# Top-k threshold search bookkeeping on the Vector engine, TensorE filler matmuls around the search rounds, and placement of the expert-input transposes

A Trainium2 kernel in raw Bass, reviewed for correctness before it was run.

## The reference

~~~python
import numpy as np
import jax
import jax.numpy as jnp
def _softmax(x, axis=-1):
    return jax.nn.softmax(x, axis=axis)
def _gelu(x):
    return jax.nn.gelu(x, approximate=True)
def _silu(x):
    return jax.nn.silu(x)
def _sigmoid(x):
    return jax.nn.sigmoid(x)
def _layernorm(x, axis=-1, eps=1e-05):
    m = jnp.mean(x, axis=axis, keepdims=True)
    v = jnp.var(x, axis=axis, keepdims=True)
    return (x - m) / jnp.sqrt(v + eps)
def _scatter_add(tgt, idx, src, axis=0):
    return tgt.at[idx].add(src)
def _segment_sum(src, seg, n):
    return jax.ops.segment_sum(src, seg, n)
kernel_name = 'mk_seq_preln_d1_jaxref_r8_8492e7'
def setup_inputs(seed: int=0):
    np.random.seed(seed)
    _w = jnp.asarray
    def _L0_attn_setup():
        import jax, jax.numpy as jnp
        import numpy as np
        from jax import lax
        NUM_LEVELS = 2
        NUM_HEADS = 16
        LN_EPS = 1e-05
        ATTN_EPS = 1e-06
        def dwconv(x, filt):
            C = x.shape[-1]
            return lax.conv_general_dilated(x, filt[:, None, :], window_strides=(1,), padding='SAME', dimension_numbers=('NWC', 'WIO', 'NWC'), feature_group_count=C)
        def linear_attention(x, num_heads):
            B, N, C = x.shape
            d = C // num_heads
            h = x.reshape(B, N, num_heads, d)
            q = jax.nn.elu(h) + 1.0
            k = q
            v = h
            kv = jnp.einsum('bnhd,bnhe->bhde', k, v)
            z = k.sum(axis=1)
            num = jnp.einsum('bnhd,bhde->bnhe', q, kv)
            den = jnp.einsum('bnhd,bhd->bnh', q, z)[..., None] + ATTN_EPS
            return (num / den).reshape(B, N, C)
        def layer_norm(x, gamma, beta):
            mu = jnp.mean(x, axis=-1, keepdims=True)
            var = jnp.mean(jnp.square(x - mu), axis=-1, keepdims=True)
            return (x - mu) * lax.rsqrt(var + LN_EPS) * gamma + beta
        key = jax.random.key(seed)
        ks = jax.random.split(key, 7)
        B, S, C, K = (8, 512, 128, 4)
        x = jax.random.normal(ks[0], (B, S, C), dtype=jnp.float32)
        scale = 1.0 / np.sqrt(K)
        h_filter = jax.random.normal(ks[1], (K, C), dtype=jnp.float32) * scale
        g_filter = jax.random.normal(ks[2], (K, C), dtype=jnp.float32) * scale
        h_synth = jax.random.normal(ks[3], (K, C), dtype=jnp.float32) * scale
        g_synth = jax.random.normal(ks[4], (K, C), dtype=jnp.float32) * scale
        norm_gamma = jnp.ones((C,), dtype=jnp.float32)
        norm_beta = jnp.zeros((C,), dtype=jnp.float32)
        return {'x': x, 'h_filter': h_filter, 'g_filter': g_filter, 'h_synth': h_synth, 'g_synth': g_synth, 'norm_gamma': norm_gamma, 'norm_beta': norm_beta}
    _L0_attn_in = _L0_attn_setup()
    def _L0_ffn_setup():
        import jax, jax.numpy as jnp
        import numpy as np
        import math
        E = 16
        TOP_K = 2
        D = 128
        F = 512
        SH = 256
        key = jax.random.key(seed)
        ks = jax.random.split(key, 10)
        s = lambda k, shape, fan: jax.random.normal(k, shape, jnp.float32) / np.sqrt(fan)
        return {'x': jax.random.normal(ks[0], (32, 32, D), jnp.float32), 'gate_w': s(ks[1], (E, D), D), 'up_w': s(ks[2], (E, F, D), D), 'up_b': s(ks[3], (E, F), D), 'gw': s(ks[4], (E, F, D), D), 'gb': s(ks[5], (E, F), D), 'down_w': s(ks[6], (E, D, F), F), 'down_b': s(ks[7], (E, D), F), 'sh_gate_w': s(ks[8], (SH, D), D), 'sh_up_w': s(ks[9], (SH, D), D), 'sh_down_w': s(jax.random.fold_in(key, 11), (D, SH), SH)}
    _L0_ffn_in = _L0_ffn_setup()
    _d = {'L0_attn_x': _L0_attn_in['x'], 'L0_attn_h_filter': _L0_attn_in['h_filter'], 'L0_attn_g_filter': _L0_attn_in['g_filter'], 'L0_attn_h_synth': _L0_attn_in['h_synth'], 'L0_attn_g_synth': _L0_attn_in['g_synth'], 'L0_attn_norm_gamma': _L0_attn_in['norm_gamma'], 'L0_attn_norm_beta': _L0_attn_in['norm_beta'], 'L0_ffn_gate_w': _L0_ffn_in['gate_w'], 'L0_ffn_up_w': _L0_ffn_in['up_w'], 'L0_ffn_up_b': _L0_ffn_in['up_b'], 'L0_ffn_gw': _L0_ffn_in['gw'], 'L0_ffn_gb': _L0_ffn_in['gb'], 'L0_ffn_down_w': _L0_ffn_in['down_w'], 'L0_ffn_down_b': _L0_ffn_in['down_b'], 'L0_ffn_sh_gate_w': _L0_ffn_in['sh_gate_w'], 'L0_ffn_sh_up_w': _L0_ffn_in['sh_up_w'], 'L0_ffn_sh_down_w': _L0_ffn_in['sh_down_w']}
    _x0 = _d['L0_attn_x']
    _d['L0_attn_x'] = jax.random.normal(jax.random.fold_in(jax.random.key(seed), 1), (2, 1024, 128), dtype=_x0.dtype)
    del _x0
    return _d
def reference(L0_attn_x, L0_attn_h_filter, L0_attn_g_filter, L0_attn_h_synth, L0_attn_g_synth, L0_attn_norm_gamma, L0_attn_norm_beta, L0_ffn_gate_w, L0_ffn_up_w, L0_ffn_up_b, L0_ffn_gw, L0_ffn_gb, L0_ffn_down_w, L0_ffn_down_b, L0_ffn_sh_gate_w, L0_ffn_sh_up_w, L0_ffn_sh_down_w):
    def _L0_attn_ref(x, h_filter, g_filter, h_synth, g_synth, norm_gamma, norm_beta):
        import jax, jax.numpy as jnp
        import numpy as np
        from jax import lax
        NUM_LEVELS = 2
        NUM_HEADS = 16
        LN_EPS = 1e-05
        ATTN_EPS = 1e-06
        def dwconv(x, filt):
            C = x.shape[-1]
            return lax.conv_general_dilated(x, filt[:, None, :], window_strides=(1,), padding='SAME', dimension_numbers=('NWC', 'WIO', 'NWC'), feature_group_count=C)
        def linear_attention(x, num_heads):
            B, N, C = x.shape
            d = C // num_heads
            h = x.reshape(B, N, num_heads, d)
            q = jax.nn.elu(h) + 1.0
            k = q
            v = h
            kv = jnp.einsum('bnhd,bnhe->bhde', k, v)
            z = k.sum(axis=1)
            num = jnp.einsum('bnhd,bhde->bnhe', q, kv)
            den = jnp.einsum('bnhd,bhd->bnh', q, z)[..., None] + ATTN_EPS
            return (num / den).reshape(B, N, C)
        def layer_norm(x, gamma, beta):
            mu = jnp.mean(x, axis=-1, keepdims=True)
            var = jnp.mean(jnp.square(x - mu), axis=-1, keepdims=True)
            return (x - mu) * lax.rsqrt(var + LN_EPS) * gamma + beta
        low = x
        highs = []
        lens = []
        for _ in range(NUM_LEVELS):
            lens.append(low.shape[1])
            l = dwconv(low, h_filter)[:, ::2]
            h = dwconv(low, g_filter)[:, ::2]
            highs.append(h)
            low = l
        low = linear_attention(low, NUM_HEADS)
        for h, L in zip(reversed(highs), reversed(lens)):
            up_l = jnp.repeat(low, 2, axis=1)[:, :L]
            up_h = jnp.repeat(h, 2, axis=1)[:, :L]
            low = dwconv(up_l, h_synth) + dwconv(up_h, g_synth)
        return layer_norm(x + low, norm_gamma, norm_beta)
    def _L0_ffn_ref(x, gate_w, up_w, up_b, gw, gb, down_w, down_b, sh_gate_w, sh_up_w, sh_down_w):
        import jax, jax.numpy as jnp
        import numpy as np
        import math
        E = 16
        TOP_K = 2
        D = 128
        F = 512
        SH = 256
        B, S, Dm = x.shape
        h = x.reshape(-1, Dm)
        T = h.shape[0]
        scores = jax.nn.sigmoid(h @ gate_w.T)
        cap = math.ceil(T / E * TOP_K)
        topk_score, topk_ids = jax.lax.top_k(scores.T, cap)
        xin = h[topk_ids]
        up = jnp.einsum('ecd,efd->ecf', xin, up_w) + up_b[:, None, :]
        g = jnp.einsum('ecd,efd->ecf', xin, gw) + gb[:, None, :]
        eo = jax.nn.silu(g) * up
        eo = jnp.einsum('ecf,edf->ecd', eo, down_w) + down_b[:, None, :]
        flat = (eo * topk_score[..., None]).reshape(-1, Dm)
        out = jnp.zeros_like(h).at[topk_ids.reshape(-1)].add(flat)
        out = out.reshape(B, S, Dm)
        shared = jax.nn.silu(jnp.einsum('bsd,fd->bsf', x, sh_gate_w)) * jnp.einsum('bsd,fd->bsf', x, sh_up_w)
        shared = jnp.einsum('bsf,df->bsd', shared, sh_down_w)
        return out + shared
    x = L0_attn_x
    x = x + _L0_attn_ref(_layernorm(x, axis=-1), L0_attn_h_filter, L0_attn_g_filter, L0_attn_h_synth, L0_attn_g_synth, L0_attn_norm_gamma, L0_attn_norm_beta)
    x = x + _L0_ffn_ref(_layernorm(x, axis=-1), L0_ffn_gate_w, L0_ffn_up_w, L0_ffn_up_b, L0_ffn_gw, L0_ffn_gb, L0_ffn_down_w, L0_ffn_down_b, L0_ffn_sh_gate_w, L0_ffn_sh_up_w, L0_ffn_sh_down_w)
    return x
_drawn_inputs = setup_inputs
def setup_inputs(seed=0):
    import zlib
    import numpy as np
    out = dict(_drawn_inputs(seed))
    spreads = {'L0_attn_norm_gamma': (1.0, 0.2), 'L0_attn_norm_beta': (0.0, 0.1)}
    factors = {}
    for name, (base, spread) in spreads.items():
        noise = np.random.default_rng([zlib.crc32(name.encode()), seed]).standard_normal(out[name].shape)
        drawn = base * np.exp(spread * noise) if base else spread * noise
        out[name] = jnp.asarray(drawn.astype(out[name].dtype))
    for name, factor in factors.items():
        out[name] = (out[name] * factor).astype(out[name].dtype)
    return out
~~~

## The kernel before

This version passed the check below.

Parts that the change does not touch are left out, as marked.

~~~python
from contextlib import ExitStack
import concourse.bass as bass
from concourse import mybir
ALU = mybir.AluOpType
ACT = mybir.ActivationFunctionType
AX = mybir.AxisListType
F32 = mybir.dt.float32
F16 = mybir.dt.float16
BF16 = mybir.dt.bfloat16
I32 = mybir.dt.int32
U32 = mybir.dt.uint32
U16 = mybir.dt.uint16
P = 128
LN_EPS = 1e-5
ATTN_EPS = 1e-6
HEAD = 8
def wavelet_attention_moe(nc, x, packed, weights, shared, down_b, out):
    NB, SEQ, C = x.shape
    TOK = NB * SEQ
    E, _, KINDS, FT, _ = weights.shape
    SHT = shared.shape[1] // KINDS
    CAP = -(-TOK * 2 // E)
    BLK = TOK // 256
    BPB = BLK // NB
    NT = TOK // P
    N1, N2 = SEQ // 2, SEQ // 4
    ROW = C + E
    GBUF = 7
    CH = CAP // P
    BITS = 30
    AHEAD = 13
    BETWEEN = (2, 2, 2, 2, 2, 2, 1, 1, 1, 1, 1, 1, 1, 0, 0, 0)
    LOW = 14
    HI = 16
    h_rows = nc.dram_tensor("h_rows", [TOK, ROW], F32)
    ctx = ExitStack()
    with ctx:
        ctx.enter_context(nc.allow_low_precision(reason="exact integers"))
        def sb(name, shape, dt=F32):
            return ctx.enter_context(nc.sbuf_tensor(name, shape, dt))
        def sem(name):
            return ctx.enter_context(nc.semaphore(name))
        bank = [ctx.enter_context(nc.psum_tensor(f"bank{i}", [P, 512], F32)) for i in range(8)]
# ... lines 44 to 75 left out
        at = [0]
        def carve(n, base=None):
            if base is not None:
                at[0] = base
# ... lines 80 to 112 left out
        SGB = 1024 // CAP
        sgate_e = sgate[:, :, :].rearrange("p t n -> p (t n)").rearrange("p (s n) -> p s n", n=CAP)
        UP_BANKS = [bank[i] for i in (0, 1, 2, 6, 7)]
# ... lines 116 to 231 left out
        PHASE = ((1, 0), (0, 1), (1, 1), (0, 2))
        TAPS = (((0, 0), (1, 1), (2, 2)), ((3, 1), (4, 2)))
# ... lines 234 to 236 left out
        NORMS = [("x", 0), ("x", 1), ("t", 0), ("t", 1), ("x1", 0), ("t", 2), ("x1", 1), ("t", 3), ("x1", 2), ("x1", 3)]
# ... lines 238 to 242 left out
        LAST = NT // 4 - 1
# ... lines 244 to 249 left out
        ROUNDS = [b for b in range(BITS - LOW - 2, -1, -2)] + [b for b in range(LOW - 2, -1, -2)]
        PERIOD = 5
        EVEN_BANK = (bank[4], bank[7])
        ROUNDS_HIGH = (BITS - LOW) // 2
# ... lines 254 to 289 left out
        def _(pool):
            step = [0]
            def link(ins):
                step[0] += 1
                ins.then_inc(s_pool, 1)
                pool.wait_ge(s_pool, step[0])
            link(pool.memset(ident[:, :], 0.0))
            pool.affine_select(out=ident[:, :], in_=ident[:, :], compare_op=ALU.not_equal, fill=1.0, base=0,
# ... lines 298 to 341 left out
            for n in range(LAST):
                for t in range(SHT):
# ... lines 344 to 347 left out
                    for k in range(0, 512, P):
                        last = pool.tensor_tensor(sh_hid[:, n % 2, t, k:k + P], sh_up[:, t, k:k + P], sgate[:, t, k:k + P],
                                                  ALU.mult)
                    last.then_inc(s_shhid, 1)
                if n:
                    shared_add(n - 1)
            shared_add(LAST - 1)
            def gather(e, c):
                g, k = divmod(e, 8)
                if e % 8 == 0 and c == 0:
                    pool.wait_ge(s_rows, g + 1)
                if e >= GBUF and c == 0:
                    pool.wait_ge(s_eo, CH * (e - GBUF + 1))
                pool.indirect_dma_start(out=gath[:, e % GBUF, c, :], out_offset=None, in_=h_rows[:, :],
                                        in_offset=bass.IndirectOffsetOnAxis(ap=rows[:, g, c, k:k + 1], axis=0),
                                        ).then_inc(s_gath[e % GBUF], 16)
            def scatter(e):
                g, k = divmod(e, 8)
                if e == 0:
                    pool.wait_ge(s_store, 16 * (NT // 4))
                else:
                    pool.wait_ge(s_scat, 16 * CH * e)
                for c in range(CH):
                    pool.wait_ge(s_eo, CH * e + c + 1)
                    pool.indirect_dma_start(out=out_rows, in_=eo[:, e % 2, c, :], in_offset=None,
                                            out_offset=bass.IndirectOffsetOnAxis(ap=rows[:, g, c, k:k + 1], axis=0),
                                            compute_op=ALU.add).then_inc(s_scat, 16)
# ... lines 375 to 389 left out
        def _(act):
# ... lines 391 to 394 left out
            def norm_tiles(those, dst, src):
                for i in those:
                    last = act.activation(dst(i), src(i), ACT.Identity, bias=shift[:, i:i + 1],
                                          scale=rstd[:, i:i + 1])
                return last
            def norm_x(b):
                act.wait_ge(s_shift, b + 1)
# ... lines 402 to 469 left out
            def count_third(r):
                act.wait_ge(s_cand, r + 1)
                act.activation(below[:, :], keys_of(r), ACT.Sign, bias=search[:, 4:5], scale=-1.0,
                               accum_out=cnt[:, 2:3]).then_inc(s_cnta, 1)
            def keep_shared(n, part):
                t, kind = divmod(part, 2)
                if kind:
                    act.wait_ge(s_shu, SHT * n + t + 1)
                    act.copy(sh_up[:, t, :], bank[2 + t][:, :]).then_inc(s_shupe, 1)
                    return
                if n:
                    act.wait_ge(s_shhid, SHT * (n - 1) + t + 1)
                act.wait_ge(s_shg, SHT * n + t + 1)
                act.activation(sgate[:, t, :], bank[t][:, :], ACT.Silu).then_inc(s_shsil, 1)
            def keep_part(r):
                n, part = divmod(r, PERIOD)
                if part < 4:
                    keep_shared(n, part)
                elif n:
                    keep_down(n - 1)
# ... lines 490 to 496 left out
            keep_down(LAST - 1)
            for part in (0, 2):
                keep_shared(LAST, part)
            for q in range(E * FT):
                e, j = divmod(q, FT)
# ... lines 502 to 504 left out
                act.activation(sgate_e[:, q % SGB, :], up_bank(q)[:, CAP:2 * CAP], ACT.Silu,
                               bias=biasT[:, 1, j, e:e + 1]).then_inc(s_sil, 1)
                if j == 2 and e > 0:
                    weigh(act, e - 1)
            weigh(act, E - 1)
        @block.vector
        def _(dve):
            step = [0]
            def link(ins):
                step[0] += 1
                ins.then_inc(s_dve, 1)
                dve.wait_ge(s_dve, step[0])
            def row_stats(n, src):
                w = norm_tiles_of(n)
                for i in range(w.start, w.stop):
                    if n <= NB and i % 4 == 0:
                        dve.wait_ge(s_x[i // 4], 16)
                    last = dve.bn_stats(stats[:, i, :], src(i))
# ... lines 523 to 525 left out
                link(last)
                dve.tensor_scalar(var_eps[:, w], mean_var[:, w, 1], LN_EPS, None, ALU.add).then_inc(s_stats, 1)
            def norm_shift(n):
                w = norm_tiles_of(n)
                dve.wait_ge(s_rstd, n)
                dve.scalar_tensor_tensor(shift[:, w], mean_var[:, w, 0], -1.0, rstd[:, w], ALU.mult, ALU.mult).then_inc(s_shift, 1)
            def norm_tiles(those, dst, src):
                for i in those:
                    last = dve.tensor_scalar(dst(i), src(i), rstd[:, i:i + 1], shift[:, i:i + 1], ALU.mult, ALU.add)
                return last
            dve.wait_ge(s_ident, 1)
            dve.tensor_reduce(pick[:, :], ident[:, :].rearrange("p (a e) -> p e a", e=8), AX.X, ALU.add)
            dve.tensor_scalar(centre[:, :], ident[:, :], -1.0 / C, None, ALU.add).then_inc(s_centre, 1)
            tok = lambda i: x_tok[:, i, :]
            row_stats(1, tok)
# ... lines 541 to 550 left out
            for b in range(NB):
                dve.wait_ge(s_xp, 2 * b + 2)
                dst = l1p[:, b, 1:N1 + 1]
                for k, (r, o) in enumerate(PHASE):
                    src = xp[:, r, b, o:o + N1]
                    if k == 0:
                        ins = dve.tensor_scalar(dst, src, taps[:, 0:1], None, ALU.mult)
                    else:
                        ins = dve.scalar_tensor_tensor(dst, src, taps[:, k:k + 1], dst, ALU.mult, ALU.add)
                    if k < 3:
                        link(ins)
                ins.then_inc(s_l1, 1)
            dve.wait_ge(s_l1, NB)
            def level2(dst, t0, k):
                src = l1p[:, :, k:k + N1:2]
                if k == 0:
                    return dve.tensor_scalar(dst, src, taps[:, t0:t0 + 1], None, ALU.mult)
                return dve.scalar_tensor_tensor(dst, src, taps[:, t0 + k:t0 + k + 1], dst, ALU.mult, ALU.add)
            def add_beta(g):
                dve.tensor_tensor(x_tok[:, group(g), :], x_tok[:, group(g), :],
                                  beta_bc.unsqueeze(1).to_broadcast([P, 4, C]), ALU.add)
            def high1(k):
                r, o = PHASE[k]
                dst, src = h1p[:, 1, 1:N1 + 1], xp[:, r, 1, o:o + N1]
                if k == 0:
                    return dve.tensor_scalar(dst, src, taps[:, 4:5], None, ALU.mult)
                return dve.scalar_tensor_tensor(dst, src, taps[:, 4 + k:5 + k], dst, ALU.mult, ALU.add)
            low2 = l2f[:, :].rearrange("p (b n) -> p b n", b=NB)
            high2 = h2p[:, :, 1:N2 + 1]
# ... lines 580 to 582 left out
            dve.wait_ge(s_l2, 1)
            link(dve.tensor_scalar(qf[:, :], l2f[:, :], 0.0, None, ALU.max))
            dve.wait_ge(s_exp, 1)
            dve.scalar_tensor_tensor(qf[:, :], expf[:, :], 1.0, qf[:, :], ALU.min, ALU.add).then_inc(s_q, 1)
# ... lines 587 to 593 left out
            for b in range(NB):
                dve.tensor_scalar(kvz[:, b, C:], same8[:, 0:P:HEAD], kv[:, b, C:C + 1], None, ALU.mult)
            dve.tensor_tensor(kvz[:, :, 0:C], kv[:, :, 0:C],
                              same8[:, :].unsqueeze(1).to_broadcast([P, NB, P]), ALU.mult).then_inc(s_kvm, 1)
            link(high1(1))
            link(high1(2))
            dve.wait_ge(s_nd, 1)
            nd = [bank[6 + b][:, 0:2 * (C + 16)].rearrange("p (t c) -> p t c", t=2) for b in range(NB)]
            dve.tensor_scalar(rden[:, 0, :, :], nd[0][:, :, C:], ATTN_EPS, None, ALU.add)
            link(dve.tensor_scalar(rden[:, 1, :, :], nd[1][:, :, C:], ATTN_EPS, None, ALU.add))
            link(dve.reciprocal(rden[:, :, :, :], rden[:, :, :, :]))
            for b in range(NB):
                dve.tensor_tensor(attn_tok[:, b, :, :].rearrange("p t (h d) -> p t h d", d=HEAD),
                                  nd[b][:, :, 0:C].rearrange("p t (h d) -> p t h d", d=HEAD),
                                  rden[:, b, :, :].unsqueeze(3).to_broadcast([P, N2 // P, C // HEAD, HEAD]),
                                  ALU.mult).then_inc(s_attn, 1)
            high1(3).then_inc(s_h1v, 1)
            dve.wait_ge(s_xna, NB)
# ... lines 612 to 614 left out
            for b in range(NB):
# ... lines 616 to 620 left out
                for k, o in TAPS[0]:
                    ins = dve.scalar_tensor_tensor(dst, ap_[:, b, o:o + N2], tap_sum(0, k),
                                                   dst if k else EVEN_BANK[b][:, 0:N2], ALU.mult, ALU.add)
                    if k < 2:
                        link(ins)
                ins.then_inc(s_r1v, 1)
            def x1_t(i):
                return x1[:, i, :]
            def stats_of_sum(g):
                dve.wait_ge(s_up1, g + 1)
                row_stats(norm_no("t", g), psum_t)
            def block_out(g):
                dve.wait_ge(s_aff, g + 1)
                link(dve.tensor_tensor(x1[:, group(g), :], x1[:, group(g), :],
                                       gamma_bc.unsqueeze(1).to_broadcast([P, 4, C]), ALU.mult))
                dve.tensor_tensor(x1[:, group(g), :], x1[:, group(g), :], x_tok[:, group(g), :], ALU.add).then_inc(s_x1b, 1)
            def stats_of_x1(g):
# ... lines 638 to 641 left out
            norm_shift(norm_no("t", 0))
            for g in range(LAST + 1):
                if g < LAST:
                    stats_of_sum(g + 1)
                if g == 0:
                    add_beta(3)
                block_out(g)
                if g:
                    norm_shift(norm_no("x1", g - 1))
                if g < LAST:
                    norm_shift(norm_no("t", g + 1))
                stats_of_x1(g)
            norm_shift(norm_no("x1", LAST))
            dve.wait_ge(s_logit, 1)
            dve.tensor_tensor(logits[:, :].rearrange("p (r e k) -> p r e k", r=2, e=E),
                              bank[4][:, 0:256].rearrange("p (r e k) -> p r e k", r=2, e=E),
                              rstd[:, :].rearrange("p (k r) -> p r k", r=2).unsqueeze(2).to_broadcast([P, 2, E, BLK]),
                              ALU.mult).then_inc(s_scaled, 1)
            dve.wait_ge(s_score, 1)
            high, low1, both = (key[:, k, :] for k in range(3))
            link(dve.tensor_scalar(bits[:, 0, :], score2[:, :].bitcast(I32), LOW, None, ALU.arith_shift_right))
            dve.tensor_copy(high, bits[:, 0, :])
            thr, reached, cand, base, ktab, found = (search[:, a:b] for a, b in ((0, 1), (1, 2), (2, 5), (5, 8), (8, 11),
                                                                                 (14, 15)))
            dve.memset(thr, -0.5)
            for k in range(3):
                dve.memset(ktab[:, k:k + 1], float(k + 1))
                last = dve.memset(cand[:, k:k + 1], float((k + 1) << ROUNDS[0]) - 0.5)
            last.then_inc(s_cand, 1)
            dve.wait_ge(s_cand, 1)
            keys = high
            for r, bit in enumerate(ROUNDS):
                for k in range(2):
                    last = dve.tensor_scalar(junk[:, k, :], keys, cand[:, k:k + 1], 0.0, ALU.is_ge, ALU.add,
                                             accum_out=cnt[:, k:k + 1])
                last.then_inc(s_cnt, 1)
                if r == 0:
                    link(dve.tensor_scalar(bits[:, 1, :], score2[:, :].bitcast(I32), (1 << LOW) - 1, None, ALU.bitwise_and))
                    dve.tensor_scalar(low1, bits[:, 1, :], 1.0, None, ALU.add)
                if bit:
                    dve.wait_ge(s_dve, step[0])
                    if r < NT - 4:
                        last = norm_tiles([4 + r], lambda i: hrow[:, i, 0:C], x1_t)
                        if r % 4 == 3:
                            last.then_inc(s_hnv, 1)
                    link(dve.scalar_tensor_tensor(base, ktab, float(1 << (bit - 2)), thr.to_broadcast([P, 3]), ALU.mult, ALU.add))
                elif r < NT - 4:
                    last = norm_tiles([4 + r], lambda i: hrow[:, i, 0:C], x1_t)
                    if r % 4 == 3:
                        last.then_inc(s_hnv, 1)
                dve.wait_ge(s_tot, r + 1)
                link(dve.tensor_scalar(search[:, 11:14], bank[5][:, 509:512], float(CAP), 0.0, ALU.is_ge, ALU.add,
                                       accum_out=reached))
                if bit:
                    dve.scalar_tensor_tensor(cand, reached.to_broadcast([P, 3]), float(1 << bit), base, ALU.mult,
                                             ALU.add).then_inc(s_cand, 1)
                    dve.wait_ge(s_cand, r + 2)
                ins = dve.scalar_tensor_tensor(thr, reached, float(1 << bit), thr, ALU.mult, ALU.add)
                step[0] += 1
                ins.then_inc(s_dve, 1)
                if not bit:
                    dve.wait_ge(s_dve, step[0])
                    link(dve.tensor_scalar(found, thr, 0.5, None, ALU.add))
                    if keys is high:
                        dve.tensor_scalar(junk[:, 0, :], high, found, float(1 << (LOW + 1)), ALU.is_gt, ALU.mult)
                        link(dve.scalar_tensor_tensor(both, high, found, low1, ALU.is_equal, ALU.mult))
                        dve.tensor_tensor(both, both, junk[:, 0, :], ALU.max)
                        dve.memset(thr, 0.5)
                        for k in range(3):
                            last = dve.memset(cand[:, k:k + 1], float((k + 1) << ROUNDS[r + 1]) + 0.5)
                        last.then_inc(s_cand, 1)
                        dve.wait_ge(s_cand, r + 2)
                        keys = both
            gt, eq, scan_gt, scan_eq = (sel[:, k, :] for k in range(4))
            slot_gt, slot_eq = slot_f[:, 0, :], slot_f[:, 1, :]
            dve.tensor_scalar(gt, both, found, 0.0, ALU.is_gt, ALU.add, accum_out=cnt[:, 0:1])
            dve.tensor_scalar(eq, both, found, 0.0, ALU.is_equal, ALU.add,
                              accum_out=cnt[:, 1:2]).then_inc(s_cnt, 1)
            dve.wait_ge(s_cnt, len(ROUNDS) + 1)
            dve.tensor_tensor_scan(scan_gt, gt, gt, 0.0, ALU.add, ALU.max)
            link(dve.tensor_tensor_scan(scan_eq, eq, eq, 0.0, ALU.add, ALU.max))
            dve.wait_ge(s_tot, len(ROUNDS) + 1)
            dve.scalar_tensor_tensor(slot_gt, scan_gt, bank[5][:, 510:511], gt, ALU.add, ALU.mult)
            dve.scalar_tensor_tensor(slot_eq, scan_eq, bank[5][:, 511:512], eq, ALU.add, ALU.mult).then_inc(s_pos, 1)
            dve.wait_ge(s_posT, 1)
            link(dve.tensor_scalar(slot_i[:, 0, :].rearrange("p (r k e) -> p r k e", r=2, k=BLK),
                                   bank[5][:, 0:256].rearrange("p (r e k) -> p r k e", r=2, k=BLK),
                                   -1.0, None, ALU.add))
            dve.tensor_scalar(slot_i[:, 1, :], slot_i[:, 0, :], 4, None, ALU.arith_shift_right)
            link(dve.tensor_scalar(slot_i[:, 2, :], slot_i[:, 0, :], HI - 1, None, ALU.bitwise_and))
            link(dve.tensor_copy(slot_h[:, :, :], slot_i[:, 1:3, :]))
            def one_hot(dst, k, g):
                part = slot_h[:, k, :].rearrange("p (n e) -> p n e", e=8)[:, g::2, :]
                return dve.tensor_tensor(dst[:, g::2, :, :], part.unsqueeze(2).to_broadcast([P, NT, HI, 8]),
                                         digit[:, :, :].unsqueeze(1).to_broadcast([P, NT, HI, 8]), ALU.is_equal)
            def times_token(g):
                lo = one_lo[:, g::2, :, :]
                tok_g = token_no[:, :].rearrange("p (n e) -> p n e", e=8)[:, g::2, :]
                return dve.tensor_tensor(lo, lo, tok_g.unsqueeze(2).to_broadcast([P, NT, HI, 8]), ALU.mult)
            def own_expert(g):
                dve.wait_ge(s_tab, g + 1)
                link(dve.tensor_tensor(ext[:, 0:P].rearrange("p (b e) -> p b e", e=8),
                                       bank[6 + g][:, 0:P].rearrange("p (b e) -> p b e", e=8),
                                       pick[:, :].unsqueeze(1).to_broadcast([P, HI, 8]), ALU.mult))
                dve.tensor_reduce(itab[:, g * HI:(g + 1) * HI], ext[:, 0:P].rearrange("p (b e) -> p b e", e=8), AX.X,
                                  ALU.add).then_inc(s_itab, 1)
# ... lines 748 to 750 left out
            def slot_rows(g):
                dve.wait_ge(s_spread, g + 1)
                link(dve.tensor_tensor(ext[:, P:2 * P].rearrange("p (g e a) -> p g e a", g=CH, e=8),
                                       bank[5][:, P:2 * P].rearrange("p (g a e) -> p g e a", g=CH, e=8),
                                       pick[:, :].unsqueeze(1).unsqueeze(1).to_broadcast([P, CH, 8, 8]), ALU.mult))
                dve.tensor_reduce(rows[:, g, :, :].rearrange("p c e -> p (c e)"),
                                  ext[:, P:2 * P].rearrange("p (m a) -> p m a", a=8), AX.X, ALU.add).then_inc(s_rows, 1)
# ... lines 758 to 766 left out
            for t in range(SHT):
                dve.wait_ge(s_shsil, SHT * LAST + t + 1)
                dve.wait_ge(s_shu, SHT * LAST + t + 1)
                dve.tensor_tensor(sh_hid[:, LAST % 2, t, :], bank[2 + t][:, :], sgate[:, t, :], ALU.mult).then_inc(s_lasthid, 1)
            own_expert(1)
            keep_table(1)
# ... lines 773 to 790 left out
            for q in range(E * FT):
# ... lines 792 to 795 left out
                dve.scalar_tensor_tensor(hidden[:, e % 2, j, :], up_bank(q)[:, 0:CAP], biasT[:, 0, j, e:e + 1],
                                         sgate_e[:, q % SGB, :], ALU.add, ALU.mult).then_inc(s_hid, 1)
                if j == 1 and e > 0:
                    add_bias(e - 1)
                if j == 2 and e + 1 < E:
                    keep_x(e + 1)
            add_bias(E - 1)
        @block.tensor
        def _(pe):
            pe.wait_ge(s_ident, 1)
            def stay_warm(n, spare):
                for _ in range(n):
                    pe.matmul(spare[:, 0:P], ident[:, :], ident[:, :], start=True, stop=True)
            stay_warm(18, bank[7])
            pe.wait_ge(s_centre, 1)
            pe.wait_ge(s_const, 16)
# ... lines 812 to 818 left out
            def analyse_high(k):
                r, o = PHASE[k]
                return pe.matmul(bank[4][:, :], diag[:, k, :], xp[:, r, 0, o:o + N1], start=(k == 0), stop=(k == 3))
            turn_xn(0, 0)
            turn_xn(0, 1)
# ... lines 824 to 831 left out
            def place(n, t):
                blk, par = divmod(4 * n + t, 2)
                return blk // BPB, par, (blk % BPB) * P, bank[n][:, t * P:(t + 1) * P]
            def add_xn(n):
                pe.wait_ge(s_xp, 2 * (n // 2) + 2)
# ... lines 837 to 840 left out
            def synth(n, those, band, d0):
                for t in those:
                    b, par, m0, dst = place(n, t)
                    for k, o in TAPS[par]:
                        last = pe.matmul(dst, band[:, b, m0 + o:m0 + o + P], diag[:, d0 + k, :], start=False,
                                         stop=(d0 == 4 and o == 2), skip_group_check=True)
                return last
            def synth2_high(n, those=range(4)):
                pe.wait_ge((s_h1a, s_h1v)[n // 2], 1)
# ... lines 850 to 861 left out
            def synth1_odd(b, band, d0):
                for k, o in TAPS[1]:
                    last = pe.matmul(bank[5 + b][:, 0:N2], diag[:, d0 + k, :], band[:, b, o:o + N2],
                                     start=(d0 == 9 and k == 3), stop=(d0 == 4 and o == 2), skip_group_check=True)
                return last
            add_xn(0)
            add_xn(1)
# ... lines 869 to 917 left out
                    pe.wait_ge(s_x1T, n - 1)
                for t in range(4):
                    last = pe.transpose(bank[6 + n % 2][:, t * P:(t + 1) * P], x1[:, 4 * n + t, :], ident[:, :])
                last.then_inc(s_x1Tp, 1)
            synth2_high(2)
            synth2_low(2)
            turn_x1(0)
            synth2_high(3)
            synth2_low(3)
            def features_T(n):
                pe.wait_ge(s_hna, 1)
                if n == 0:
                    pe.wait_ge(s_x1T, LAST + 1)
                if n:
                    pe.wait_ge(s_hnv, n)
                if n >= 2:
                    pe.wait_ge(s_hT, n - 1)
                for t in range(4):
                    last = pe.transpose(bank[6 + n % 2][:, t * P:(t + 1) * P], hrow[:, 4 * n + t, 0:C], ident[:, :])
                last.then_inc(s_hTp, 1)
            def router(n):
                pe.wait_ge(s_x1T, n + 1)
                for t in range(4):
                    blk, par = divmod(4 * n + t, 2)
                    o = par * P + blk
                    last = pe.matmul(bank[4][:, o:par * P + P:BLK], x1T[:, n % 2, t * P:(t + 1) * P], gate_cT[:, :],
                                     start=True, stop=True)
                return last
            WARM_T = (0, 8, 8, 0)
            WARM_1 = 2
            WARM_I, WARM_E, WARM_S, WARM_L, WARM_C = 0, 0, 3, 3, 3
            pe.wait_ge(s_gc, 1)
            for g in range(1, LAST + 1):
                turn_x1(g)
                router(g - 1)
                stay_warm(WARM_T[g], bank[5])
            last = router(LAST)
            last.then_inc(s_logit, 1)
            stay_warm(WARM_L, bank[7])
            pe.wait_ge(s_scaled, 1)
            for r in range(2):
                last = pe.transpose(bank[5][:, r * P:(r + 1) * P], logits[:, r * P:(r + 1) * P], ident[:, :])
            last.then_inc(s_scT, 1)
            features_T(0)
            pe.wait_ge(s_masks, 1)
            def count(n):
                pe.wait_ge(s_cand, n)
                pe.matmul(bank[5][:, 509:512], same8_bf[:, :], cnt[:, 4:7], start=True, stop=False, skip_group_check=True)
                pe.wait_ge(s_cnta, n)
                pe.matmul(bank[5][:, 511:512], neg_half8[:, :], cnt[:, 2:3], start=False, stop=False, skip_group_check=True)
                pe.wait_ge(s_cnt, n)
                pe.matmul(bank[5][:, 509:511], same8_bf[:, :], cnt[:, 0:2], start=False, stop=True,
                          skip_group_check=True).then_inc(s_tot, 1)
            def shared_up(n, t, kind):
                if n:
                    pe.wait_ge((s_shsil, s_shupe)[kind], SHT * (n - 1) + t + 1)
                pe.wait_ge(s_hT, n + 1)
                rhs = hT[:, 4 * n:4 * n + 4, :].rearrange("p i t -> p (i t)")
                pe.matmul(bank[2 * kind + t][:, :], sh_wT[:, 2 * kind + t, :], rhs, start=True,
                          stop=True).then_inc((s_shg, s_shu)[kind], 1)
            def shared_down(n, t):
                if n < LAST:
                    pe.wait_ge(s_shhid, SHT * (n + 1))
                else:
                    pe.wait_ge(s_lasthid, SHT)
                if n:
                    pe.wait_ge(s_shdn, n)
                for k in range(SHT):
                    last = pe.matmul(bank[4][:, t * P:(t + 1) * P], sh_hid[:, n % 2, k, t * P:(t + 1) * P], sh_wT[:, 4 + k, :],
                                     start=(k == 0), stop=(k == SHT - 1))
                if t == 3:
                    last.then_inc(s_shout, 1)
            pe.wait_ge(s_shw, 16)
            pe.wait_ge(s_score, 1)
            for r in range(len(ROUNDS)):
                count(r + 1)
                n, part = divmod(r, PERIOD)
                if n < LAST and part < 4:
                    shared_up(n, part // 2, part % 2)
                    if n:
                        shared_down(n - 1, part)
                if r in (3, 7, 11):
                    features_T((r + 1) // 4)
            pe.wait_ge(s_cnt, len(ROUNDS) + 1)
            pe.matmul(bank[5][:, 510:511], earlier[:, :], cnt[:, 0:1], start=True, stop=True)
            pe.matmul(bank[5][:, 511:512], same8_bf[:, :], cnt[:, 0:1], start=True, stop=False)
            pe.matmul(bank[5][:, 511:512], earlier[:, :], cnt[:, 1:2], start=False, stop=True).then_inc(s_tot, 1)
            for t in range(4):
                shared_down(LAST - 1, t)
            pe.wait_ge(s_pos, 1)
            for r in range(2):
                for k in range(2):
                    last = pe.matmul(bank[5][:, r * P:(r + 1) * P], slot_f[:, k, r:256:2], ident_h[:, :], start=(k == 0),
                                     stop=(k == 1))
            last.then_inc(s_posT, 1)
            for t in range(4):
                shared_up(LAST, t // 2, t % 2)
            stay_warm(WARM_I, bank[6])
            def table(g):
                pe.wait_ge(s_hot, g + 1)
                for i in range(NT):
                    n = 2 * i + g
                    last = pe.matmul(bank[6 + g][:, 0:P], one_hi[:, n, :, :].rearrange("p a e -> p (a e)"),
                                     one_lo[:, n, :, :].rearrange("p b e -> p (b e)"), start=(i == 0), stop=(i == NT - 1))
                last.then_inc(s_tab, 1)
            def turn_table(g):
                pe.wait_ge(s_itab, g + 1)
                pe.transpose(bank[5][0:HI, 0:P], itab[:, g * HI:(g + 1) * HI], ident[:, :]).then_inc(s_itT, 1)
            def spread(g):
                pe.wait_ge(s_itTe, g + 1)
                pe.matmul(bank[5][:, P:2 * P], sel_lo[:, :], itabT[:, g * P:(g + 1) * P], start=True,
                          stop=True).then_inc(s_spread, 1)
# ... lines 1030 to 1033 left out
            pe.wait_ge(s_shsil, SHT * (LAST + 1))
            stay_warm(WARM_1, bank[1])
            pe.wait_ge(s_rows, 1)
            turn_table(1)
            spread(1)
            def turn_x(e):
                pe.wait_ge(s_gath[e % GBUF], 16 * CH * (e // GBUF + 1))
                if e == 0:
                    pe.wait_ge(s_rows, 2)
                else:
                    pe.wait_ge(s_xs, e)
                for c in range(CH):
                    last = pe.transpose(bank[5][:, c * P:(c + 1) * P], gath[:, e % GBUF, c, 0:C], ident[:, :])
                last.then_inc(s_xsT, 1)
            LAG = 2
            def down(q):
                e, j = divmod(q, FT)
                pe.wait_ge(s_hid, q + 1)
                if q == FT:
                    pe.wait_ge(s_lastbase, 1)
                if j == 0 and e >= 2:
                    pe.wait_ge(s_eb, e - 1)
                for c in range(CH):
                    last = pe.matmul(bank[3 + e % 2][:, c * P:(c + 1) * P], hidden[:, e % 2, j, c * P:(c + 1) * P],
                                     wT[:, e, 2, j, :], start=(j == 0 and c == 0), stop=(j == FT - 1),
                                     skip_group_check=True)
                if j == FT - 1:
                    last.then_inc(s_dn, 1)
            for t in range(4):
                shared_down(LAST, t)
            turn_x(0)
            for q in range(E * FT):
                e, j = divmod(q, FT)
                if j == 0:
                    pe.wait_ge(s_wT[e], 16)
                    pe.wait_ge(s_xs, e + 1)
                if q >= len(UP_BANKS):
                    pe.wait_ge(s_hid, q - len(UP_BANKS) + 1)
                pe.matmul(up_bank(q)[:, 0:CAP], wT[:, e, 0, j, :], xselT[:, e % 2, :], start=True, stop=True)
                pe.matmul(up_bank(q)[:, CAP:2 * CAP], wT[:, e, 1, j, :], xselT[:, e % 2, :], start=True,
                          stop=True).then_inc(s_gu, 1)
                if q >= LAG:
                    down(q - LAG)
                if j == 1 and e + 1 < E:
                    turn_x(e + 1)
            for q in range(E * FT - LAG, E * FT):
                down(q)
_OUTS = [((2, 1024, 128), 'float32')]
def _laid_out(inputs):
    import numpy as np
    v = {k: np.asarray(a) for k, a in inputs.items()}
    attn = lambda n: v["L0_attn_" + n]
    ffn = lambda n: v["L0_ffn_" + n]
    E, F, D = ffn("up_w").shape
    ft, sh = F // 128, ffn("sh_up_w").shape[0] // 128
    bias = [b.reshape(E, ft, 128).transpose(2, 1, 0).reshape(128, ft * E) for b in (ffn("up_b"), ffn("gb"))]
    packed = np.concatenate([attn(n).T for n in ("h_filter", "g_filter", "h_synth", "g_synth")]
                            + [ffn("gate_w").T] + bias
                            + [np.broadcast_to(attn(n), (128, D)) for n in ("norm_gamma", "norm_beta")], axis=1)
    rise = [w.reshape(E, ft, 128, D).transpose(0, 3, 1, 2) for w in (ffn("up_w"), ffn("gw"))]
    fall = ffn("down_w").reshape(E, D, ft, 128).transpose(0, 3, 2, 1)
    weights = np.stack(rise + [fall], axis=2)
    s_rise = [w.reshape(sh, 128, D).transpose(2, 0, 1) for w in (ffn("sh_gate_w"), ffn("sh_up_w"))]
    s_fall = ffn("sh_down_w").reshape(D, sh, 128).transpose(2, 1, 0)
    shared = np.concatenate(s_rise + [s_fall], axis=1)
    return {n: np.ascontiguousarray(a) for n, a in (("x", attn("x")), ("packed", packed), ("weights", weights),
                                                    ("shared", shared), ("down_b", ffn("down_b")))}
def kernel(**inputs):
    import numpy as _np
    import concourse.bacc as _bacc
    from concourse import mybir as _mybir
    from concourse.bass_utils import run_bass_kernel_spmd as _run
    nc = _bacc.Bacc("TRN2", target_bir_lowering=False, num_devices=1)
    arrays, args = {}, []
    for name, a in _laid_out(inputs).items():
        arrays[f"in_{name}_dram"] = a
        args.append(nc.dram_tensor(f"in_{name}_dram", a.shape, _mybir.dt.from_np(a.dtype), kind="ExternalInput").ap())
    for i, (shape, dtype) in enumerate(_OUTS):
        dt = _mybir.dt.from_np(_np.dtype(dtype))
        args.append(nc.dram_tensor(f"out_{i}_dram", shape, dt, kind="ExternalOutput").ap())
    wavelet_attention_moe(nc, *args)
    r = _run(nc, [arrays], core_ids=[0])
    return r.results[0]["out_0_dram"]
~~~

## The change

The update of the search threshold is taken off the path between one round's candidates and the next round's counts: the raise of each round with a nonzero `bit` is remembered in `owed` and issued after the next counts, while the other engines work on them. TensorE receives filler matmuls before the search and at every fifth round, so that its clock does not fall back during the waits. In the expert loop the transpose of the next expert's gathered rows moves from `j == 1` to `j == 2`, nearer to the point where the Vector engine consumes it.

~~~diff
--- before.py
+++ after.py
@@ -668,17 +668,22 @@
                 dve.memset(ktab[:, k:k + 1], float(k + 1))
                 last = dve.memset(cand[:, k:k + 1], float((k + 1) << ROUNDS[0]) - 0.5)
             last.then_inc(s_cand, 1)
             dve.wait_ge(s_cand, 1)
+            def raise_thr(bit):
+                return dve.scalar_tensor_tensor(thr, reached, float(1 << bit), thr, ALU.mult, ALU.add)
             keys = high
+            owed = None
             for r, bit in enumerate(ROUNDS):
                 for k in range(2):
                     last = dve.tensor_scalar(junk[:, k, :], keys, cand[:, k:k + 1], 0.0, ALU.is_ge, ALU.add,
                                              accum_out=cnt[:, k:k + 1])
                 last.then_inc(s_cnt, 1)
                 if r == 0:
                     link(dve.tensor_scalar(bits[:, 1, :], score2[:, :].bitcast(I32), (1 << LOW) - 1, None, ALU.bitwise_and))
                     dve.tensor_scalar(low1, bits[:, 1, :], 1.0, None, ALU.add)
+                if owed is not None:
+                    link(raise_thr(owed))
                 if bit:
                     dve.wait_ge(s_dve, step[0])
                     if r < NT - 4:
                         last = norm_tiles([4 + r], lambda i: hrow[:, i, 0:C], x1_t)
@@ -695,13 +700,12 @@
                 if bit:
                     dve.scalar_tensor_tensor(cand, reached.to_broadcast([P, 3]), float(1 << bit), base, ALU.mult,
                                              ALU.add).then_inc(s_cand, 1)
                     dve.wait_ge(s_cand, r + 2)
-                ins = dve.scalar_tensor_tensor(thr, reached, float(1 << bit), thr, ALU.mult, ALU.add)
-                step[0] += 1
-                ins.then_inc(s_dve, 1)
-                if not bit:
-                    dve.wait_ge(s_dve, step[0])
+                    owed = bit
+                else:
+                    owed = None
+                    link(raise_thr(bit))
                     link(dve.tensor_scalar(found, thr, 0.5, None, ALU.add))
                     if keys is high:
                         dve.tensor_scalar(junk[:, 0, :], high, found, float(1 << (LOW + 1)), ALU.is_gt, ALU.mult)
                         link(dve.scalar_tensor_tensor(both, high, found, low1, ALU.is_equal, ALU.mult))
@@ -944,9 +948,9 @@
                                      start=True, stop=True)
                 return last
             WARM_T = (0, 8, 8, 0)
             WARM_1 = 2
-            WARM_I, WARM_E, WARM_S, WARM_L, WARM_C = 0, 0, 3, 3, 3
+            WARM_I, WARM_E, WARM_S, WARM_L, WARM_C = 0, 0, 6, 3, 10
             pe.wait_ge(s_gc, 1)
             for g in range(1, LAST + 1):
                 turn_x1(g)
                 router(g - 1)
@@ -986,8 +990,9 @@
                     last = pe.matmul(bank[4][:, t * P:(t + 1) * P], sh_hid[:, n % 2, k, t * P:(t + 1) * P], sh_wT[:, 4 + k, :],
                                      start=(k == 0), stop=(k == SHT - 1))
                 if t == 3:
                     last.then_inc(s_shout, 1)
+            stay_warm(WARM_C, bank[7])
             pe.wait_ge(s_shw, 16)
             pe.wait_ge(s_score, 1)
             for r in range(len(ROUNDS)):
                 count(r + 1)
@@ -995,8 +1000,10 @@
                 if n < LAST and part < 4:
                     shared_up(n, part // 2, part % 2)
                     if n:
                         shared_down(n - 1, part)
+                if part == 4:
+                    stay_warm(WARM_S, bank[6 + n % 2])
                 if r in (3, 7, 11):
                     features_T((r + 1) // 4)
             pe.wait_ge(s_cnt, len(ROUNDS) + 1)
             pe.matmul(bank[5][:, 510:511], earlier[:, :], cnt[:, 0:1], start=True, stop=True)
@@ -1073,9 +1080,9 @@
                 pe.matmul(up_bank(q)[:, CAP:2 * CAP], wT[:, e, 1, j, :], xselT[:, e % 2, :], start=True,
                           stop=True).then_inc(s_gu, 1)
                 if q >= LAG:
                     down(q - LAG)
-                if j == 1 and e + 1 < E:
+                if j == 2 and e + 1 < E:
                     turn_x(e + 1)
             for q in range(E * FT - LAG, E * FT):
                 down(q)
 _OUTS = [((2, 1024, 128), 'float32')]
~~~

## The check

The check is the build for the chip, then a run in the instruction-level simulator with its race detector on. The run must end, and the outputs must be finite and agree with the reference within bounds. The ways it can end:

A. it passes
B. a data race: two accesses to the same memory (SBUF, PSUM or DRAM) that nothing orders, a PSUM bank conflict among them
C. a semaphore race: a wait that different increments can meet, or an increment or clear that is not ordered with a wait and can change what the wait sees
D. deadlock or hang: instructions wait on each other for ever, whether the build finds the cycle, the simulator stops, or the run times out
E. NaN or inf turns up in an output or on the way
F. wrong values: finite, but they differ from the reference by more than the check allows
G. a read of memory that was never written or still holds another tile's data, or an access out of bounds
H. the build refuses the kernel: no space, an operand or instruction that the hardware rules do not allow, or a check of the builder such as low-precision accumulation
I. the chip stops the program with an error

## The review, before the run

**Threshold recurrence.** `ROUNDS` is 14, 12, …, 0 (8 rounds) followed by 12, …, 0 (7 rounds), so r runs from 0 to 14 and `bit` is 0 at r=7 and r=14.
- In round r, `base` needs `thr` with every raise up to r-1. `link(raise_thr(owed))` stands after the counts and before `base`, so `base` reads the raised value.
- `cand = reached * 2^bit + base` is unchanged.
- At r=7, `owed` is 2 and is paid. `link(raise_thr(bit))` with bit 0 then follows the new `reached`, and `found` comes after it.
- `owed = None` keeps r=8 from raising the threshold that was just reset by `dve.memset(thr, 0.5)`. At r=0 nothing is owed.
- The arithmetic and its operand values are the same as before.

**Hazards in `search`.**
- `reached` is written by a linked instruction in round r-1. It is overwritten in round r only after the linked raise and after `s_tot`, so the deferred read sees the old round's value.
- Every raise of `thr` in the rounds is linked. The memsets of `thr` precede a later DVE memset whose `s_cand` increment is waited on.
- ACT reads only `search[:, 4:5]`. The raise writes column 0, so they share no bytes.
- `cand` is still rewritten only after `s_tot`, which follows `s_cnta`.

**Counts.** The old code incremented `step` by hand and waited later; now `link` does both, so `s_dve` and `step` agree. `s_cand` still reaches 1 + 7 + 1 = 9 at r=7, as `r + 2` asks.

**Filler matmuls and PSUM.** These deserve the least trust, because banks 6 and 7 also carry `features_T` results that another engine reads out.
- `stay_warm(WARM_C, bank[7])`: the last earlier result there that another engine reads is `turn_x1(3)`. `router(LAST)` and `features_T(0)` both waited for `s_x1T` to reach 4. `features_T(0)` itself uses bank 6.
- r=4, n=0, bank 6: holds `features_T(0)`. `shared_up(0, …)` waited for `s_hT` >= 1 at r=0. At this point `features_T(1)` is in bank 7.
- r=9, n=1, bank 7: holds `features_T(1)`. `shared_up(1, …)` waited for `s_hT` >= 2 at r=5. `features_T(3)` fills bank 7 only at r=11.
- r=14, n=2, bank 6: holds `features_T(2)`. `shared_up(2, …)` waited for `s_hT` >= 3 at r=10. `table(0)` writes this bank later from the same engine.

Each filler is `start=True, stop=True`. The Trainium skill's PSUM page says a starting matmul clears written-bits over its whole bank in the quadrants it writes. No accumulation group is open in bank 6 or 7 at these points; the counts are in bank 5 and the shared path in banks 0 to 4. The operand `ident` stays constant. If the omitted lines also use `WARM_S` or `WARM_C`, they only repeat an existing filler more often.

**`turn_x` at `j == 2`.** At q=4e+2 PE issues the up matmuls, then `down(4e)`, then `turn_x(e+1)`.
- `down(4e)` needs `s_hid` >= 4e+1 and, for e >= 2, `s_eb` >= e-1. DVE produces both before its `keep_x(e+1)`, which follows hidden part 4e+2.
- That hidden part needs the up matmuls of q=4e+2, and those are issued before `down`. No cycle arises.
- `s_lastbase`, needed by `down(4)`, now also stands before `turn_x(2)`. Its producer is not shown. It would have to sit after DVE's `keep_x(2)` to close a cycle, yet PE cannot pass q=6 without it.
- PE already waited for `s_xs` >= e+1 at `j == 0`, so bank 5 is free. The old `xselT` slot was last read by expert e-1's up matmuls, earlier in PE order.
- `gath` is reused only after `s_eo` of the old expert, which comes long after its transpose.

**Progress in the rounds.** `features_T(1..3)` wait for `s_hnv` from rounds 3, 7 and 11. DVE issues those norms before waiting for that round's `s_tot`, and PE's `count` comes before `features_T`. The extra linked raise precedes the norm and waits on DVE only.

**Shapes and build.** `raise_thr` uses the [P,1] views of the old instruction. The fillers have the form already used with `bank[7]`.

Chances: A 93, B 2.5, C 0.5, D 2, E 0.3, F 1, G 0.3, H 0.3, I 0.1.

Forecast: A

## The result

The version passed the check. It also gave the right result on a Trainium2 chip.

## An earlier try

An earlier version of this change failed with a data race:

~~~text
PsumBankConflict: PSUM bank conflict (core 0): Activation READ(bank4) and the earlier PE WRITE(bank4) both use PSUM bank 4, partitions 0-31, and nothing orders them: the earlier instruction is PE instruction #302 and engine Activation is only synchronized with PE instructions through #296. Two engines may not access one 2048-byte PSUM bank within the same 32-partition quadrant at the same time, reads included and whether or not their bytes overlap (here partitions 0-127 on PE and 0-127 on Activation): the bank is one single-ported RAM per partition and the hardware does not arbitrate. On trn2 the NEFF runs to completion and NRT reports TRAINIUM_NC_ERROR_TYPE_PSUM_COLLISION (NRT_EXEC_COMPLETED_WITH_ERR, code 1004), a colliding read can return corrupted data and a colliding Activation or DVE write is mostly dropped; measured for every pairing of a PE write, an Activation read or write and a DVE read or write in one block, clean across quadrants and across banks. Order the two with a semaphore wait, or put them on different banks. (neuron-cc's scheduler fences such pairs, in a pass concourse does not run; Tile serializes the accesses to each PSUM bank.)
[cut]
~~~

From that version to this one:

~~~diff
--- before.py
+++ after.py
@@ -663,50 +663,54 @@
             dve.tensor_copy(high, bits[:, 0, :])
             thr, reached, cand, base, ktab, found = (search[:, a:b] for a, b in ((0, 1), (1, 2), (2, 5), (5, 8), (8, 11),
                                                                                  (14, 15)))
             dve.memset(thr, -0.5)
             for k in range(3):
                 dve.memset(ktab[:, k:k + 1], float(k + 1))
                 last = dve.memset(cand[:, k:k + 1], float((k + 1) << ROUNDS[0]) - 0.5)
             last.then_inc(s_cand, 1)
             dve.wait_ge(s_cand, 1)
+            def raise_thr(bit):
+                return dve.scalar_tensor_tensor(thr, reached, float(1 << bit), thr, ALU.mult, ALU.add)
             keys = high
+            owed = None
             for r, bit in enumerate(ROUNDS):
                 for k in range(2):
                     last = dve.tensor_scalar(junk[:, k, :], keys, cand[:, k:k + 1], 0.0, ALU.is_ge, ALU.add,
                                              accum_out=cnt[:, k:k + 1])
                 last.then_inc(s_cnt, 1)
                 if r == 0:
                     link(dve.tensor_scalar(bits[:, 1, :], score2[:, :].bitcast(I32), (1 << LOW) - 1, None, ALU.bitwise_and))
                     dve.tensor_scalar(low1, bits[:, 1, :], 1.0, None, ALU.add)
+                if owed is not None:
+                    link(raise_thr(owed))
                 if bit:
                     dve.wait_ge(s_dve, step[0])
                     if r < NT - 4:
                         last = norm_tiles([4 + r], lambda i: hrow[:, i, 0:C], x1_t)
                         if r % 4 == 3:
                             last.then_inc(s_hnv, 1)
                     link(dve.scalar_tensor_tensor(base, ktab, float(1 << (bit - 2)), thr.to_broadcast([P, 3]), ALU.mult, ALU.add))
                 elif r < NT - 4:
                     last = norm_tiles([4 + r], lambda i: hrow[:, i, 0:C], x1_t)
                     if r % 4 == 3:
                         last.then_inc(s_hnv, 1)
                 dve.wait_ge(s_tot, r + 1)
                 link(dve.tensor_scalar(search[:, 11:14], bank[5][:, 509:512], float(CAP), 0.0, ALU.is_ge, ALU.add,
                                        accum_out=reached))
                 if bit:
                     dve.scalar_tensor_tensor(cand, reached.to_broadcast([P, 3]), float(1 << bit), base, ALU.mult,
                                              ALU.add).then_inc(s_cand, 1)
                     dve.wait_ge(s_cand, r + 2)
-                ins = dve.scalar_tensor_tensor(thr, reached, float(1 << bit), thr, ALU.mult, ALU.add)
-                step[0] += 1
-                ins.then_inc(s_dve, 1)
-                if not bit:
-                    dve.wait_ge(s_dve, step[0])
+                    owed = bit
+                else:
+                    owed = None
+                    link(raise_thr(bit))
                     link(dve.tensor_scalar(found, thr, 0.5, None, ALU.add))
                     if keys is high:
                         dve.tensor_scalar(junk[:, 0, :], high, found, float(1 << (LOW + 1)), ALU.is_gt, ALU.mult)
                         link(dve.scalar_tensor_tensor(both, high, found, low1, ALU.is_equal, ALU.mult))
                         dve.tensor_tensor(both, both, junk[:, 0, :], ALU.max)
                         dve.memset(thr, 0.5)
                         for k in range(3):
                             last = dve.memset(cand[:, k:k + 1], float((k + 1) << ROUNDS[r + 1]) + 0.5)
                         last.then_inc(s_cand, 1)
@@ -992,19 +996,19 @@
             pe.wait_ge(s_score, 1)
             for r in range(len(ROUNDS)):
                 count(r + 1)
                 n, part = divmod(r, PERIOD)
                 if n < LAST and part < 4:
                     shared_up(n, part // 2, part % 2)
                     if n:
                         shared_down(n - 1, part)
                 if part == 4:
-                    stay_warm(WARM_S, bank[4])
+                    stay_warm(WARM_S, bank[6 + n % 2])
                 if r in (3, 7, 11):
                     features_T((r + 1) // 4)
             pe.wait_ge(s_cnt, len(ROUNDS) + 1)
             pe.matmul(bank[5][:, 510:511], earlier[:, :], cnt[:, 0:1], start=True, stop=True)
             pe.matmul(bank[5][:, 511:512], same8_bf[:, :], cnt[:, 0:1], start=True, stop=False)
             pe.matmul(bank[5][:, 511:512], earlier[:, :], cnt[:, 1:2], start=False, stop=True).then_inc(s_tot, 1)
             for t in range(4):
                 shared_down(LAST - 1, t)
             pe.wait_ge(s_pos, 1)
~~~

## Which parts matter

Each of these was run through the same check:

- the change without its part at lines 681 to 681 (from `if bit:`) of the kernel before: gave wrong values ("output 0 (2, 1024, 128): relative error 3.767e-01 (under 2e-2 is asked for); farthest at (0, 138, 71): -5.630423069000244 for -0.8247698545455933")
- the change without its part at lines 699 to 703 (from `ins = dve.scalar_tensor_tensor(thr, reached, float(1 << bit), thr, ALU`) of the kernel before: passed the check

## Why

**The deferred raise keeps the recurrence.** A round computes `base` from `thr` and then `cand` from `reached` and `base`. The raise owed from round r-1 must therefore reach `thr` before round r's `base`, and must read round r-1's `reached`.

`link(raise_thr(owed))` stands after the counts and before `base`. The next write of `reached` comes only after `dve.wait_ge(s_tot, r + 1)`, and `link` makes DVE wait for the raise itself. In the other direction, `base` is linked too, so the next raise cannot overwrite `thr` under it.

The run without the insertion before `if bit:` decides the first half: relative error 3.767e-01. In that form `owed` is recorded but never paid, so only the two raises with bit 0 remain, at r=7 and r=14. All coarser digits of the threshold are lost, and the values are finite but wrong.

The run without the part that replaced the immediate raise passed. There `owed` stays `None`, and the old raise after `cand` does the work. Either placement is correct, so the deferral is about scheduling and repairs nothing.

Two slips would break it, neither run:
- Keeping the immediate raise and also setting `owed = bit` would raise twice.
- Leaving out `owed = None` at r=7 would pay a stale 2 at r=8, on top of the threshold just reset by `dve.memset(thr, 0.5)`.

**The fillers need a bank whose last result has been read.** The earlier try used `stay_warm(WARM_S, bank[4])` and failed with an Activation read of bank 4 against a PE write that nothing ordered.

Bank 4 receives `shared_down(n - 1, part)` in parts 0 to 3. Its last matmul increments `s_shout`, and part 4 is where ACT's `keep_part` calls `keep_down(n - 1)`. The fillers ran at part 4 with no wait for that read. ACT's part 4 does nothing at n=0, so r=9 fits the report; the body of `keep_down` and the call sites are left out, so the trip is not pinned from the print. The filler also writes columns 0 to 127, where `shared_down(…, 0)` had put its result.

With `bank[6 + n % 2]` the trips are:
- r=4, bank 6: `features_T(0)` was there. `shared_up(0, …)` at r=0 waited for `s_hT` >= 1. `features_T(1)`, issued at r=3, is in bank 7.
- r=9, bank 7: `features_T(1)` was there. `shared_up(1, …)` at r=5 waited for `s_hT` >= 2. `features_T(2)` is in bank 6.
- r=14, bank 6: `features_T(2)` was there. `shared_up(2, …)` at r=10 waited for `s_hT` >= 3. `features_T(3)` is in bank 7.

PE has thus already waited for the reader each time. The other parity would put the filler at r=4 onto the bank that `features_T(1)` filled one round before, with no wait on `s_hT` between (not run).

`stay_warm(WARM_C, bank[7])` follows `router(LAST)`, which waited for `s_x1T` >= 4. The version before already ran `stay_warm(WARM_L, bank[7])` right after `router(LAST)`.

**The moved transpose.** At `j == 2`, `turn_x(e + 1)` now follows `down(4e)`. PE has issued the up matmuls of q=4e+2 by then, and DVE's `keep_x(e + 1)` follows that hidden part, so no cycle appears in the code shown. `turn_x(2)` now also stands behind the wait for `s_lastbase` inside `down(4)`. The producer is left out; the passing run shows that it does not depend on that transpose.

**Not settled.** No run isolates the moved transpose, the counts 10 and 6, or the effect of any part on time. The increments of `s_hT` and `s_x1T` are in omitted lines, so that they follow the bank reads is inferred from the names and the clean race check.

## On a chip

The chip gave the right result, but nothing shown tells whether the fillers or the deferred raise saved any time. The Trainium skill's page "TensorE: Matmul & The Clock Gate" says the clock follows activity in a free-running window of about 3.4 µs, so whether 10 and 6 small matmuls keep it up is a question for a profile on hardware.

## The review in hindsight

The forecast was right. The deciding step was the walk through the fillers by round, bank and `s_hT` value, after naming them as the place that "deserve[s] the least trust". The earlier try shows that this was where the change could fail: the same fillers on bank 4 raced with an Activation read. The recurrence check was also right, and the run without the paid raise confirms that it carries the values.

Two closings were thinner than they read. "The old `xselT` slot was last read by expert e-1's up matmuls, earlier in PE order" is true but names no wait that orders DVE's write after those reads. The order comes through what DVE consumes first: `keep_x(e + 1)` follows DVE's hidden part of expert e, made from later up matmuls, and by the names it takes the output of `turn_x(e + 1)`, also later in PE order. On `s_lastbase`, "PE cannot pass q=6 without it" does not rule out a cycle; with the producer left out, only the run did. The small chance kept for D reflected that fairly.

## What to carry to other kernels

When a filler matmul is added to keep TensorE busy, treat its target as a real PSUM write: for every trip, name the last result in that bank, its reader, and the wait on PE that proves the read is over. When an update is deferred to the next trip, check that it is paid before the first use, that its inputs are still the old trip's, and that it is cancelled where the state is reset. An unpaid update here gave finite wrong values, and the filler on a bank whose read nothing ordered against it gave a bank conflict.
